# A change to a kernel

A Trainium2 kernel in raw Bass. Each change is traced through the code before it is run; then its result is given, and at the end why.

## The inputs

From the reference program:

~~~python
kernel_name = 'mk_metaformer_d2_conv_nchw128_r4_c515b0'
~~~

The reference program's inputs, by name, type and shape:

~~~text
x: float32 [4, 32, 28, 28]
L0_conv_w_shift1: float32 [32, 32, 1, 1]
L0_conv_w_add1: float32 [32, 32, 1, 1]
L0_conv_bn1_gamma: float32 [32]
L0_conv_bn1_beta: float32 [32]
L0_conv_bn1_mean: float32 [32]
L0_conv_bn1_var: float32 [32]
L0_conv_w_shift2: float32 [32, 32, 3, 3]
L0_conv_w_add2: float32 [32, 32, 3, 3]
L0_conv_bn2_gamma: float32 [32]
L0_conv_bn2_beta: float32 [32]
L0_conv_bn2_mean: float32 [32]
L0_conv_bn2_var: float32 [32]
L0_ffn_ffn_w1: float32 [33, 19, 32, 128]
L0_ffn_ffn_b1: float32 [33, 19, 128]
L0_ffn_ffn_w2: float32 [33, 19, 128, 32]
L0_ffn_ffn_b2: float32 [33, 19, 32]
L0_ffn_wq: float32 [33, 19, 32, 32]
L0_ffn_wk: float32 [33, 19, 32, 32]
L0_ffn_wv: float32 [33, 19, 32, 32]
L0_ffn_wo: float32 [33, 19, 32, 32]
L0_ffn_attn_mask: bool [33, 19]
L0_ffn_ffn_mask: bool [33, 19]
L1_conv_w1: float32 [32, 32, 3, 3]
L1_conv_b1: float32 [32]
L1_conv_w2: float32 [32, 32, 3, 3]
L1_conv_b2: float32 [32]
L1_conv_s_in: float32 [1]
L1_conv_s_a1: float32 [1]
L1_conv_s_a2: float32 [1]
L1_ffn_sigma: float32 [16]
L1_ffn_phi: float32 [1024, 16]
L1_ffn_M_u: float32 [4, 3, 32, 32]
L1_ffn_M_phi_plus: float32 [4, 16, 32, 32]
L1_ffn_M_phi_minus: float32 [4, 16, 32, 32]
L1_ffn_log_weights: float32 [4]
L1_ffn_gumbel: float32 [4]
~~~

## The kernel

This version passes the check below. Parts that the changes do not touch are left out, as marked.

~~~python
from contextlib import ExitStack, contextmanager
import concourse.bass as bass
from concourse import mybir
F32 = mybir.dt.float32
BF16 = mybir.dt.bfloat16
I32 = mybir.dt.int32
U32 = mybir.dt.uint32
U8 = mybir.dt.uint8
ALU = mybir.AluOpType
ACT = mybir.ActivationFunctionType
AX = mybir.AxisListType
ds = bass.ds
P = 128
NIMG, C, SIDE = 4, 32, 28
T = SIDE * SIDE
QU = T // 4
HT = T // 2
HROWS = SIDE // 2
PS_ = SIDE + 2
PADF = 904
EI = 98
NB, NOPS, HID = 33, 19, 128
STEPS = (4, 8)
WARM = dict(inputs=6, means=4, squares=2, deviations=3, scaled=4, sums=2, copies=9, evictions=3, shifts=1, relus=3, further=8, rises=2, weights=4, projections=8)
OPW = 1024
QT, NQ = 112, 7
NK = 16
NPH = T // 2
LEAD = NK * (NPH + 1) - 2 * NIMG * T
SCALED = (9, 25, 2)
MIXED_AT = (9, 18)
QC, Q0 = (4 * QT, 3 * QT), (0, 4 * QT)
PR = 4
ADDS = (5, 4)
ADDED = (0, 5, 9)
LE, LO = NPH + 127, NPH + 128
QE = NPH - 2 * P
MAGIC = 12582912.0
ROW = NPH + 16
SCALE = float(C) ** -0.5
SEGS = [(0, 49, 3), (49, 98, 2), (98, 196, 1), (196, 392, 0)]
PC = dict(g=0, be=2, mu=4, va=6, cb=8, sc=10, lw=13, gu=17, sg=21, n=25)
_c, CC = 0, {}
for _n, _w in (("bones", 128), ("vsel", 32), ("spread", 512), ("eps5", 1), ("eps6", 1), ("head", 0), ("ident", 128), ("nident", 128), ("sel1", 256), ("sel2", 256), ("corr", 128),
               ("perm", 128), ("zero", 128), ("ones", 128), ("dsel", 128), ("dmask", 1),
               ("iota", 4), ("blk4", NB), ("opw", NOPS)):
    CC[_n] = _c
    _c += _w
CC["n"] = _c
def on_scalar(c8, cg=0):
    return c8 in (1, 4, 6)
RG = 5
CQ = 8
NG = CQ + 9 * CQ
ON_ACT = [on_scalar(g % CQ) for g in range(NG)]
ACT_UPTO = [sum(ON_ACT[:g]) for g in range(NG + 1)]
DVE_UPTO = [g - a for g, a in enumerate(ACT_UPTO)]
@contextmanager
def far_unless(e, value, mark, align=False):
    n = e.bass.next_id()
    e.br_lt(value, 1, on_true=f"far_past_{n}", on_false=f"far_on_{n}").branch_hint(mark)
    with e.bass.body(f"far_on_{n}", valid_engines=[e.engine]):
        yield
        if align:
            e.addr_align(256, offset=0, max_nops=0)
        e.br(f"far_past_{n}")
    e.bass.switch_bb(f"far_past_{n}")
def further_steps(e, taken, step):
    with e.Fori(0, STEPS[0]):
        with e.If(taken() > 0):
            with e.Fori(0, STEPS[1]):
                c = taken()
                with e.If(c > 0):
                    step(c)
                e.nop()
        e.nop()
def active_steps(e, code, step, announced=(), align=False):
    def taken():
        return e.snap(code, min_val=0, max_val=4 * NB + 7)
    assert 2 + STEPS[0] * STEPS[1] >= NB
    with e.If(taken() > 0):
        step(taken())
        with e.If(taken() > 0):
            step(taken())
            if announced:
                with far_unless(e, taken(), announced[-1], align):
                    further_steps(e, taken, step)
            else:
                with e.If(taken() > 0):
                    further_steps(e, taken, step)
def build(nc, x, par, con, ws1, wa1c, wa1r, ws2, wa2c, wa2r, amt, fmt, fwa, fwb, aw,
          cw1, cw2, phe, pho, mpp, mpm, mu, out):
    with ExitStack() as ctx:
        def sb(name, shape, dt=F32):
            return ctx.enter_context(nc.sbuf_tensor(name, shape, dt))
        def sem(name):
            return ctx.enter_context(nc.semaphore(name))
        PS = ctx.enter_context(nc.psum_tensor("PS", [P, 8, 512], F32))
        X = sb("X", [P, T]); XN = sb("XN", [P, T])
        TMP = sb("TMP", [P, NIMG * PS_ * PS_])
        XC, SQ, SD, RS = (TMP[:, n * T:n * T + T] for n in range(4))
        SDC = sb("SDC", [P, QU]); RSC = sb("RSC", [P, QU]); Y1 = sb("Y1", [P, T])
        H1P = sb("H1P", [P, PADF]); S2P = sb("S2P", [P, PADF])
        Y2R = TMP[:, :].rearrange("p (b t) -> p b t", b=NIMG)
        X1 = sb("X1", [P, T]); HSUM = sb("H", [P, PS_ * SIDE]); H = HSUM[:, 0:T]
        pool_ = sb("pool_", [P, 2 * NQ * T + NK * (NPH + 1)])
        RING = pool_[:, LEAD:LEAD + RG * NIMG * T].rearrange("p (n b t) -> p n b t", n=RG, b=NIMG)
        HO = pool_[:, 0:NK * (NPH + 1)].rearrange("p (k t) -> p k t", k=NK)
        arena = pool_[:, NK * (NPH + 1):]
        HIDT = arena[:, 0:4 * T].rearrange("p (n t) -> p n t", n=8)
        UEV = arena[:, 0:4 * T].rearrange("p (n t) -> p n t", n=8)
        HE = sb("HE", [P, NK, NPH])
        QZ = sb("QZ", [P, 4, T])
        Y1R = QZ
        PAR = sb("PAR", [P, PC["n"]]); CON = sb("CON", [P, CC["n"]])
        WS1 = sb("WS1", [P, P]); DMK = sb("DMK", [P, 1]); CORRN = sb("CORRN", [P, C])
        VSEL2 = sb("VSEL2", [P, 2, C]); SPR2 = sb("SPR2", [P, 512])
        WA1 = sb("WA1", [P, CQ]); WA1R = sb("WA1R", [P, C])
        WS2 = sb("WS2", [P, 9, P]); WA2 = sb("WA2", [P, 9 * CQ]); WA2R = sb("WA2R", [P, 9 * C])
        BN = sb("BN", [P, 24])
        AMT = sb("AMT", [P, NOPS * NB], U8); FMT = sb("FMT", [P, NOPS * NB], U8)
        AMF = HSUM[:, 0:NOPS * NB]; KEYT = sb("KEYT", [P, NOPS * NB])
        LOOK = sb("LOOK", [P, NOPS * NB]); NEXT = sb("NEXT", [P, NOPS]); CAND = sb("CAND", [P, NOPS]); MX8 = sb("MX8", [P, 8])
        KMAX = sb("KMAX", [P, 1]); PREV = sb("PREV", [P, 1])
        TOK = sb("TOK", [P, 1]); KINT = sb("KINT", [P, 1], I32); PINT = sb("PINT", [P, 1], I32)
        W1R = sb("W1R", [P, HID + 1]); W2S = sb("W2S", [P, C + 1])
        B2C = sb("B2C", [P, 1])
        B1S = W2S[:, C:C + 1]; B2S = W1R[:, HID:HID + 1]
        W4R = sb("W4R", [P, 4, C])
        VT = sb("VT", [P, NIMG, NQ * C])
        TOPS = sb("TOPS", [P, NQ, NIMG]); REST = sb("REST", [P, NQ, NIMG])
        MB = sb("MB", [P, NQ, P], BF16); MROW = sb("MROW", [P, T], BF16)
        IDB = sb("IDB", [P, QT], BF16); MINUS = sb("MINUS", [P, QT], BF16)
        CEN = sb("CEN", [P, P])
        XS9 = Y1
        UT = WS2[:, 0:8, :]
        KEYS = Y1; QT_ = QZ[:, 0, :]
        NUM = RS; DEN = SD
        PT = arena[:, 0:PR * NIMG * QC[0]].rearrange("p (n b t) -> p n b t", n=PR, b=NIMG)
        RISE = arena[:, 0:2 * NIMG * HT].rearrange("p (n b t) -> p n b t", n=2, b=NIMG)
        APART = arena[:, 8 * HT:9 * HT]
        ACC = arena[:, PR * NIMG * QC[0]:(PR + 1) * NIMG * QC[0]].rearrange("p (b t) -> p b t", b=NIMG)
        CW1 = sb("CW1", [P, 9 * P]); CW2 = sb("CW2", [P, 9 * P])
        CQ1 = sb("CQ1", [P, 9 * P], BF16); CQ2 = sb("CQ2", [P, 9 * P], BF16)
        XQP = H1P[:, 0:PADF // 2].bitcast(BF16); HQP = H1P[:, PADF // 2:PADF].bitcast(BF16)
        WS1N = CQ2[:, 0:2 * C].bitcast(F32)
        WS2N = CQ1[:, 0:9 * 2 * C].bitcast(F32).rearrange("p (k m) -> p k m", k=9)
        NMG = sb("NMG", [P, 1])
        WMX = sb("WMX", [P, 2]); WRW = sb("WRW", [P, 2]); QS = sb("QS", [P, 24])
        MPP = sb("MPP", [P, 4, P]); MPM = sb("MPM", [P, 4, P]); MSC = sb("MSC", [P, 4, P])
        ASEG = sb("ASEG", [P, 2, 4, P]); MUR = sb("MUR", [P, 4, 96]); MUS = sb("MUS", [P, 4, 96])
        MUL = sb("MUL", [P, 4, C]); ULAG = QZ
        TAPS = sb("TAPS", [P, 2, 4, 8]); STK = sb("STK", [P, C])
        SCL = TMP[:, 0:64 * C].rearrange("p (o g i e) -> p o g i e", o=2, g=4, i=8)
        HDE = arena[:, 4 * T:4 * T + NK * P].rearrange("p (k t) -> p k t", k=NK)
        HDO = arena[:, 4 * T + NK * P:4 * T + NK * (2 * P + 1)].rearrange("p (k t) -> p k t", k=NK)
        UTD = TMP[:, 64 * C:64 * C + 2 * P].rearrange("p (c m) -> p c m", c=2)
        ENDS = XN[:, 0:NIMG * 28].rearrange("p (b t) -> p b t", b=NIMG)
        GMIX = XN[:, 128:256]
        WSM = sb("WSM", [P, 48]); WIX = sb("WIX", [P, 8], U32)
        UPZ = CW1[:, 0:2 + 1024]
        URV = CW2[:, 0:1024]
        def con_(name, w=None, rows=P):
            a = CC[name]
            return CON[0:rows, a:a + (w or P)]
        def par_(name, i=0, w=1):
            return PAR[:, PC[name] + i:PC[name] + i + w]
        def half(ap, h):
            return ap[:, h * HT:(h + 1) * HT]
        def quarter(ap, q):
            return ap[:, q * QU:(q + 1) * QU]
        def eighth(ap, e):
            return ap[:, e * EI:(e + 1) * EI]
        def rows(ap, h, dh=0, dw=0):
            v = ap[:, 0:PS_ * PS_].rearrange("p (a b) -> p a b", a=PS_)
            return v[:, h * HROWS + dh:h * HROWS + dh + HROWS, dw:dw + SIDE]
        def spans(ap, step):
            return bass.AP(ap.tensor, ap.offset, [ap.ap[0], [step, 2], [1, QE]])
        def bank(b, w=HT, rows_=slice(0, P)):
            return PS[rows_, b, 0:w]
        def window(tap):
            v = Y2R.rearrange("p b (r c) -> p b r c", r=PS_)
            return v[:, :, tap // 3:tap // 3 + SIDE, tap % 3:tap % 3 + SIDE]
        def inner(b0, h, n=2):
            v = Y2R.rearrange("p b (r c) -> p b r c", r=PS_)
            return v[:, b0:b0 + n, 1 + h * HROWS:1 + h * HROWS + HROWS, 1:1 + SIDE]
        def grid(ap):
            return ap.rearrange("p (a b) -> p a b", b=SIDE)
        SEL = {True: con_("sel1", 256).rearrange("p (c m) -> p c m", c=CQ),
               False: con_("sel2", 256).rearrange("p (c m) -> p c m", c=CQ)}
        def by_image(src, n, c0=0, w=None):
            return [(slice(32 * b, 32 * b + 32), bass.AP(src.tensor, c0 + 8 * n * b, [[32 * n, 4], [n, 8], [1, w or n]])) for b in range(NIMG)]
        s = {n: sem(n) for n in (
# ... lines 194 to 198 left out
            "read_on tok_mm tok_hid ffn_wa ffn_wb att_w ffn_h1 hid_act hid_dve ffn_out ffn_h bias_kept att_proj keys_done q_done v_proj v_done "
            "sc_rise sc_done rise_out top_go st_done top_step top_split top_rows row_dve exp_done acc_done den_done pv_done num_out den_out att_scaled att_wo att_h "
            "wmx_part wmx_rows wmx_row wmx_bc q_sc q_chain cq_chain cq_done x2_ready q_xin cc_done cv_relu cv_q x3_ready x3_sum "
            "wexp w_fill w_soft u_mixed w_chain sg_ready d_chain d_ready taps_in stacked g_scaled g_made g_out ends_zero ends_in lags_in ut_done ut_act ut_dve ut_diff strip_diff u_plain u_first u_done uev_act uev_sum uev_dve mix_done y_ready stored"
        ).split()}
        ctx.enter_context(nc.allow_non_contiguous_dma("weights' rows are short"))
        block = ctx.enter_context(nc.Block())
        @block.sync
        def _(sp):
# ... lines 208 to 232 left out
            sp.dma_start(SPR2[4:P, :], con[0:P - 4, CC["spread"]:CC["spread"] + 512]).then_inc(s["spread_in"], 16)
            assert LEAD >= 0 and NG % RG == 0
            sp.wait_ge(s["ring_free"], NG - 3)
            sp.dma_start(HO[:, :, :], bass.AP(pho.tensor, 0, [[1, P], [LO, NK], [1, NPH + 1]])).then_inc(s["strip_in"], 16)
# ... lines 237 to 240 left out
            def fetch():
# ... lines 242 to 247 left out
                with sp.If((c & 1) > 0):
                    sp.dma_start(W4R[:, :, :].rearrange("p i m -> p (i m)"),
                                 aw[ds(w, 1), :, :].broadcast_to([NIMG, C, 4 * C])).then_inc(s["att_w"], 16)
                    sp.reg_add(ops, ops, 1)
# ... lines 252 to 260 left out
            def step(c):
                sp.wait_ge(s["decided"], sp.snap(ops, min_val=1, max_val=2 * NB) + 1)
                sp.sem_inc(s["sp_woke"], 1)
                fetch()
# ... lines 265 to 277 left out
        def _(g):
            hd = CC["head"]
            g.dma_start(CON[:, 0:QU], con[:, 0:QU]).then_inc(s["con_mean"], 16)
            g.dma_start(CON[:, QU:hd], con[:, QU:hd]).then_inc(s["con_head"], 16)
            g.dma_start(CON[:, hd:], con[:, hd:]).then_inc(s["con_in"], 16)
            g.memset(H1P[:, :], 0.0).then_inc(s["pads"], 1)
            g.memset(S2P[:, :], 0.0).then_inc(s["pads"], 1)
# ... lines 285 to 329 left out
        def _(a):
            def squares():
                for h in range(2):
                    a.wait_ge(s["sx_cent"], h + 1)
                    a.activation(half(SQ, h), bank(4 + h), ACT.Square).then_inc(s["sx_sq"], 1)
            def deviations(k, eps):
                a.wait_ge(s["ln_var"], k + 1)
                w = EI if k else QU
                a.activation(SDC[:, 0:w], bank(2, w), ACT.Sqrt, bias=con_(eps, 1)).then_inc(s["ln_sd"], 1)
            def norm(k, eps):
                for h in range(2):
                    if k == 0:
                        a.wait_ge(s["ln_cent"], h + 1)
                    else:
                        a.wait_ge(s["ln_mean"], 2 * (k - k // 3) + h + 1)
                    a.activation(half(SQ, h), half(XC, h) if k == 0 else bank(h), ACT.Square).then_inc(s["ln_sq"], 1)
                deviations(k, eps)
            a.dma_start(half(X, 1), half(x, 1)).then_inc(s["x_low_in"], 16)
            a.wait_ge(s["con_head"], 16)
# ... lines 349 to 431 left out
            def step(c):
                with a.If((c & 1) > 0):
# ... lines 434 to 437 left out
                    a.activation(WSM[:, 44:45], con_("eps6", 1), ACT.Exp)
                    for j in range(NQ):
                        for p in range(2):
                            a.wait_ge(s["sc_rise"], k * 14 + (2 * j + p + 1))
# ... lines 442 to 445 left out
                    a.wait_ge(s["v_proj"], k + 1)
                    a.activation(VT[0:QT, :, :], PS[0:QT, 0:4, 0:C * NQ], ACT.Copy).then_inc(s["v_done"], 1)
                    def sums_out(ch):
                        a.wait_ge(s["pv_done"], k * 14 + (NQ * ch + NQ))
                        a.activation(NUM[:, Q0[ch]:Q0[ch] + QC[ch]], bank(6, QC[ch]), ACT.Copy).then_inc(s["num_out"], 1)
                    for st in range(2 * NQ):
                        ch = st // NQ
                        for pair in range(2):
                            u = 2 * st + pair
                            a.wait_ge(s["st_done"], k * 28 + (u + 1))
                            if st >= PR:
                                a.wait_ge(s["pv_done"], k * 14 + (st - PR + 1))
                                was, at = (st - PR) // NQ, (st - PR) % NQ
                                if at <= ADDS[was]:
                                    a.wait_ge(s["acc_done"], k * ADDED[2] + (ADDED[was] + max(at, 1)))
                            a.activation(PT[0:QT, st % PR, 2 * pair:2 * pair + 2, 0:QC[ch]],
                                         PS[0:QT, 2 * ((u + 2) % 3):2 * ((u + 2) % 3) + 2, 0:QC[ch]], ACT.Exp, scale=SCALE).then_inc(s["exp_done"], 1)
                        if st == NQ:
                            sums_out(0)
                    sums_out(1)
# ... lines 466 to 488 left out
            a.activation(WSM[:, 44:45], con_("eps6", 1), ACT.Sqrt)
            squares()
            deviations(2, "eps6")
            for i in range(2):
                for h in range(2):
# ... lines 494 to 513 left out
        def _(v):
            nln = 0
            nb = 1
            def bl(ins):
                nonlocal nb
                nb += 1
                ins.then_inc(s["bn_chain"], 1)
                v.wait_ge(s["bn_chain"], nb)
# ... lines 522 to 559 left out
            def wl(ins):
                nonlocal nw
                nw += 1
                ins.then_inc(s["w_chain"], 1)
                v.wait_ge(s["w_chain"], nw)
            def gates():
                v.wait_ge(s["par_in"], 80)
                wl(v.tensor_tensor(WSM[:, 0:4], par_("lw", 0, 4), par_("gu", 0, 4), ALU.add))
                v.tensor_reduce(WSM[:, 13:14], WSM[:, 0:4], AX.X, ALU.max).then_inc(s["bn_chain"], 1)
                v.wait_ge(s["bn_chain"], 1)
                wl(v.tensor_scalar(WSM[:, 4:8], WSM[:, 0:4], WSM[:, 13:14], None, ALU.subtract))
# ... lines 571 to 582 left out
            for g in range(CQ):
                if not ON_ACT[g]:
                    if g >= RG:
                        v.wait_ge(s["ring_free"], g - RG + 1)
# ... lines 587 to 595 left out
            v.wait_ge(s["cw_in"], 32)
            v.tensor_reduce(WMX[:, 0:1], CW1[:, :], AX.X, ALU.max, apply_absolute_value=True).then_inc(s["wmx_part"], 1)
            v.tensor_reduce(WMX[:, 1:2], CW2[:, :], AX.X, ALU.max, apply_absolute_value=True).then_inc(s["wmx_part"], 1)
            b4 = con_("blk4", NB, 1).unsqueeze(1).to_broadcast([1, NOPS, NB])
            kt = KEYT[0:1, :].rearrange("p (o b) -> p o b", o=NOPS)
            lk = LOOK[0:1, :].rearrange("p (o b) -> p o b", o=NOPS)
            def look_ahead():
                v.scalar_tensor_tensor(lk, b4, PREV[0:1, :], kt, ALU.is_lt, ALU.mult)
                v.drain()
                v.tensor_reduce(NEXT[0:1, :], lk, AX.X, ALU.max)
                v.drain()
                v.tensor_tensor(NEXT[0:1, :], NEXT[0:1, :], con_("opw", NOPS, 1), ALU.add)
                v.drain()
            def past():
                v.tensor_single_scalar(PINT[0:1, :], KINT[0:1, :], OPW - 4, ALU.bitwise_and)
                v.drain()
                v.tensor_copy(PREV[0:1, :], PINT[0:1, :])
                v.drain()
# ... lines 614 to 625 left out
            def ql(ins):
                nonlocal nq
                nq += 1
                ins.then_inc(s["q_chain"], 1)
                v.wait_ge(s["q_chain"], nq)
            def widest():
                v.wait_ge(s["wmx_rows"], 1)
                v.tensor_reduce(WRW[0:1, :], PS[0:1, 0, 0:256].rearrange("p (a b) -> p a b", a=2), AX.X, ALU.max).then_inc(s["wmx_row"], 1)
            def scales():
                v.wait_ge(s["wmx_bc"], 1)
                ql(v.tensor_scalar(QS[:, 0:2], PS[:, 1, 0:2], 1.0 / 127.0, None, ALU.mult))
                v.reciprocal(QS[:, 2:4], QS[:, 0:2]).then_inc(s["q_sc"], 1)
                ql(v.reciprocal(QS[:, 4:7], par_("sc", 0, 3)))
                ql(v.tensor_tensor(QS[:, 8:10], QS[:, 0:2], par_("sc", 0, 2), ALU.mult))
                ql(v.reciprocal(QS[:, 12:14], QS[:, 8:10]))
                ql(v.tensor_tensor(QS[:, 14:16], par_("cb", 0, 2), QS[:, 12:14], ALU.mult))
# ... lines 642 to 644 left out
            def box(step):
                if step == 0:
                    v.wait_ge(s["s2_ready"], 2)
                    v.tensor_tensor(hs, y2[:, :, 0:SIDE], y2[:, :, 1:1 + SIDE], ALU.add).then_inc(s["xs9_chain"], 1)
                else:
                    v.wait_ge(s["xs9_chain"], step)
                if step == 1:
                    v.tensor_tensor(hs, hs, y2[:, :, 2:2 + SIDE], ALU.add).then_inc(s["xs9_chain"], 1)
                if step == 2:
                    v.tensor_tensor(xs, hs[:, 0:SIDE, :], hs[:, 1:1 + SIDE, :], ALU.add).then_inc(s["xs9_chain"], 1)
                if step == 3:
                    v.tensor_tensor(xs, xs, hs[:, 2:2 + SIDE, :], ALU.add).then_inc(s["xs9_ready"], 1)
            nd = 0
            def dl(ins):
                nonlocal nd
                nd += 1
                ins.then_inc(s["d_chain"], 1)
# ... lines 662 to 677 left out
            def u_mixers(i):
                v.wait_ge(s["u_mixed"], i)
                if i == 0:
                    v.tensor_scalar(MUS[:, 0, :], MUR[:, 0, :], WSM[:, 24:25], None, ALU.mult).then_inc(s["u_mixed"], 1)
                else:
                    v.scalar_tensor_tensor(MUS[:, i, :], MUR[:, i, :], WSM[:, 24 + i:25 + i], MUS[:, i - 1, :],
                                           ALU.mult, ALU.add).then_inc(s["u_mixed"], 1)
            def quantised(i, step):
                src = (CW1, CW2)[i]
                if step == 0:
                    v.wait_ge(s["q_sc"], 1)
                    v.tensor_scalar(src[:, :], src[:, :], QS[:, 2 + i:3 + i], -128.0, ALU.mult, ALU.max).then_inc(s["cq_chain"], 1)
                if step == 1:
                    v.wait_ge(s["cq_chain"], 2 * i + 1)
                    v.tensor_scalar(src[:, :], src[:, :], 127.0, MAGIC, ALU.min, ALU.add).then_inc(s["cq_chain"], 1)
            def biases():
                ql(v.tensor_scalar(QS[:, 14:16], QS[:, 14:16], -2.0 ** 31, 2.0 ** 31, ALU.max, ALU.min))
                ql(v.tensor_scalar(QS[:, 16:18], QS[:, 14:16], MAGIC, -MAGIC, ALU.add, ALU.add))
                ql(v.tensor_tensor(QS[:, 18:20], QS[:, 14:16], QS[:, 14:16], ALU.mult))
                ql(v.tensor_scalar(QS[:, 18:20], QS[:, 18:20], 2.0 ** 44, None, ALU.is_lt))
                ql(v.tensor_tensor(QS[:, 16:18], QS[:, 16:18], QS[:, 14:16], ALU.subtract))
                ql(v.tensor_tensor(QS[:, 16:18], QS[:, 16:18], QS[:, 18:20], ALU.mult))
                ql(v.tensor_tensor(QS[:, 16:18], QS[:, 16:18], QS[:, 14:16], ALU.add))
                ql(v.tensor_tensor(QS[:, 10:12], QS[:, 16:18], QS[:, 8:10], ALU.mult))
            nk = 0
            def kl(ins):
                nonlocal nk
                nk += 1
                ins.then_inc(s["key_chain"], 1)
                v.wait_ge(s["key_chain"], nk)
# ... lines 708 to 717 left out
            for n in range(9 * CQ):
# ... lines 719 to 738 left out
                if n in (54, 56):
                    quantised(1, (n - 54) // 2)
                if not ON_ACT[g]:
                    v.wait_ge(s["ring_free"], g - RG + 1)
                    unit = RING[:, g % RG, :, :].rearrange("p b (r c) -> p b r c", r=SIDE)
# ... lines 744 to 757 left out
            def decide(count, b):
                v.wait_ge(s["row_done"], count)
                row = PS[0:1, b, ROW:ROW + NOPS]
                v.tensor_reduce(KMAX[0:1, :], row, AX.X, ALU.max)
                v.drain()
                v.scalar_tensor_tensor(CAND[0:1, :], row, KMAX[0:1, :], NEXT[0:1, :], ALU.is_equal, ALU.mult)
                v.drain()
                v.tensor_reduce(KMAX[0:1, :], CAND[0:1, :], AX.X, ALU.max)
                v.drain()
                v.tensor_copy(KINT[0:1, :], KMAX[0:1, :]).then_inc(s["decided"], 1)
                v.drain()
# ... lines 769 to 777 left out
            def residual():
                v.tensor_tensor(X[:, :], X1[:, :], H[:, :], ALU.add).then_inc(s["x2_ready"], 1)
# ... lines 780 to 788 left out
            def step(c):
# ... lines 790 to 794 left out
                with v.If((c & 1) > 0):
# ... lines 796 to 801 left out
                    v.tensor_copy(half(KEYS, 1), bank(3)).then_inc(s["keys_done"], 1)
                    for j in range(NQ):
                        for b in range(NIMG):
                            if b % 2 == 0:
# ... lines 806 to 818 left out
                    v.tensor_copy(part[2], REST[0:QT, :, :]).then_inc(s["top_split"], 1)
                    for ch in range(2):
                        v.wait_ge(s["top_rows"], k * 2 + ch + 1)
                        v.tensor_copy(MROW[:, Q0[ch]:Q0[ch] + QC[ch]], bank(6 + ch, QC[ch])).then_inc(s["row_dve"], 1)
                    def added(ch, i):
                        st, w = NQ * ch + i, QC[ch]
                        v.wait_ge(s["exp_done"], k * 28 + (2 * st + 2))
                        if i > 1:
                            v.wait_ge(s["acc_done"], k * ADDED[2] + (ADDED[ch] + i - 1))
                        v.tensor_tensor(ACC[0:QT, :, 0:w], PT[0:QT, (st - 1) % PR, :, 0:w] if i == 1 else ACC[0:QT, :, 0:w],
                                        PT[0:QT, st % PR, :, 0:w], ALU.add).then_inc(s["acc_done"], 1)
                    for i in range(1, ADDS[0] + 1):
                        added(0, i)
                    v.wait_ge(s["den_done"], k * 2 + 1)
                    v.tensor_copy(DEN[:, 0:QC[0]], bank(7, QC[0])).then_inc(s["den_out"], 1)
                    v.drain()
# ... lines 835 to 837 left out
                    v.wait_ge(s["num_out"], k * 2 + 1)
                    v.tensor_tensor(NUM[:, 0:QC[0]], NUM[:, 0:QC[0]], DEN[:, 0:QC[0]], ALU.mult).then_inc(s["att_scaled"], 1)
                    for i in range(2, ADDS[1] + 1):
                        added(1, i)
                    v.wait_ge(s["den_done"], k * 2 + 2)
                    v.reciprocal(DEN[:, QC[0]:T], bank(7, QC[1]))
                    v.drain()
# ... lines 845 to 865 left out
            def strip_step(g, odd):
                k = slice(4 * g, 4 * g + 4)
                if odd:
                    ins = v.tensor_tensor(HDO[:, k, :], HO[:, k, P:2 * P + 1], HO[:, k, 0:P + 1], ALU.subtract)
                else:
                    ins = v.tensor_tensor(HDE[:, k, :], HE[:, k, P:2 * P], HE[:, k, 0:P], ALU.subtract)
                ins.then_inc(s["strip_diff"], 1)
            def first_strips():
                v.wait_ge(s["strip_in"], 32)
                strip_step(0, 0)
                strip_step(0, 1)
            norm(2, X, lambda h: half(XN, h), None, first_strips)
            def hold(src, recip, low, high, tmp):
                ql(v.tensor_scalar(tmp, src, recip, low, ALU.mult, ALU.max))
                ql(v.tensor_scalar(tmp, tmp, high, MAGIC, ALU.min, ALU.add))
# ... lines 881 to 894 left out
            def summed():
                v.wait_ge(s["x3_ready"], 2)
                v.tensor_tensor(X1[:, :], X[:, :], RS[:, :], ALU.add).then_inc(s["x3_sum"], 1)
# ... lines 898 to 906 left out
            for u in range(64):
# ... lines 908 to 913 left out
                v.tensor_tensor(y[:, P:2 * P], low[:, QE:QE + P], y[:, P:2 * P], ALU.add).then_inc(s["uev_dve"], 1)
                if u % 16 in (4, 8) and u < 48:
                    strip_step(u // 16 + 1, u % 16 // 8)
                if SCALED[0] <= u < SCALED[1] and (u - SCALED[0]) % SCALED[2] == 0:
                    n = (u - SCALED[0]) // SCALED[2]
                    o, gg = n // 4, n % 4
# ... lines 920 to 933 left out
        def _(t):
            def mm(out_, lhsT, rhs, start=True, stop=True):
                return t.matmul(out_, lhsT, rhs, start=start, stop=stop, skip_group_check=True)
            def keep_warm(n, src=CON, b=3):
                for _ in range(n):
                    mm(bank(b, QU), src[:, 0:P], src[:, 0:QU])
            def token(col, by, b):
                mm(PS[0:1, b, ROW:ROW + 32], col, by).then_inc(s["row_done"], 1)
            def bridge(b=3):
                mm(bank(b, 1), con_("ident"), CON[:, 0:1])
            def spread(k, h, to):
                if k:
                    for e in range(4):
                        q = 2 * h + e // 2
                        by = SPR2[:, :] if e % 2 else con_("spread", 512)
                        last = mm(PS[:, to + h, EI * e:EI * e + EI], by[:, P * q:P * q + P], RSC[:, 0:EI])
                    return last
                for q in (2 * h, 2 * h + 1):
                    last = mm(PS[:, to + h, QU * (q % 2):QU * (q % 2) + QU], con_("spread", 512)[:, P * q:P * q + P], RSC[:, :])
                return last
            def norm(k, src, ready=None, summed=None):
# ... lines 955 to 958 left out
                for h in range(2):
# ... lines 960 to 963 left out
                    if summed:
                        last = mm(bank(h), CEN[:, :], half(summed, h), False, True)
                    else:
                        last = mm(bank(h), CEN[:, :] if k else con_("bones"), half(src, h))
                    last.then_inc(s["ln_mean"], 1)
                    if k == 1 and h == 0:
                        token(X1[:, 0:1], con_("ident", 32), 6)
                if k == 1:
                    mm(bank(4), CEN[:, :], half(X1, 0), True, False)
                elif k == 3:
                    keep_warm(WARM["squares"])
                else:
                    keep_warm(WARM["means"])
                for q in range(4):
                    if q % 2 == 0:
# ... lines 979 to 982 left out
            def variance(k, q):
                if k:
                    for e in range(2):
                        last = mm(PS[32 * q:32 * q + 32, 2, 0:EI], VSEL2[:, e, :], eighth(SQ, 2 * q + e), e == 0, e == 1)
                    return last
                return mm(PS[32 * q:32 * q + 32, 2, 0:QU], con_("vsel", C), quarter(SQ, q))
            def rest(k):
                if k == 1:
                    mm(bank(5), CEN[:, :], half(X1, 1), True, False)
                else:
                    keep_warm(WARM["deviations"])
                if k == 0:
                    t.wait_ge(s["con_head"], 16)
                t.wait_ge(s["ln_rs"], k + 1)
                for h in range(2):
                    spread(k, h, 0).then_inc(s["ln_bc"], 1)
            t.wait_ge(s["idle_src"], 1)
            keep_warm(WARM["inputs"], XC)
            t.wait_ge(s["con_mean"], 16)
            norm(0, X)
# ... lines 1003 to 1009 left out
            def group(g, fresh=False):
# ... lines 1011 to 1020 left out
                for h in range(2):
                    if first and h:
                        t.wait_ge(s["dve_unit"], DVE_UPTO[g + 1])
                    if second and h:
                        t.wait_ge(s["act_unit"], ACT_UPTO[g + 1])
                    for b in range(NIMG):
                        last = mm(PS[32 * b:32 * b + 32, 6 + h, 0:HT], SEL[ON_ACT[g]][:, g % CQ, :], half(RING[:, g % RG, b, :], h), fresh, False)
                        if final and 4 * h + b < 7:
                            last.then_inc(s["adder_done"], 1)
                last.then_inc(s["ring_free"], 1)
            t.wait_ge(s["con_in"], 16)
            t.wait_ge(s["y1_dve"], 1)
            keep_warm(WARM["evictions"], b=6)
            t.wait_ge(s["y1_ready"], 2)
            t.wait_ge(s["y1_dve"], 2)
            t.wait_ge(s["corr_in"], 1)
            for h in range(2):
                for b in range(NIMG):
                    mm(PS[32 * b:32 * b + 32, 6 + h, 0:HT], CORRN[C * h:C * h + C, :], half(Y1R[C * h:C * h + C, b, :], h), True, False)
            for g in range(CQ):
                group(g)
            keep_warm(WARM["shifts"], b=5)
            t.wait_ge(s["ws_rep"], 10)
            for tap in range(9):
                for h in range(2):
                    if tap == 0:
                        t.wait_ge(s["h1_ready"], h + 1)
                    for b in range(NIMG):
                        q = slice(32 * b, 32 * b + 32)
                        last = mm(grid(bank(b, HT, slice(64 * h, 64 * h + 64))), WS2[q, tap, 0:64],
                                  rows(H1P, h, tap // 3, tap % 3)[q], tap == 0, tap == 8)
            last.then_inc(s["c2_done"], 1)
            keep_warm(WARM["copies"], b=7)
            t.wait_ge(s["y2_ready"], 4)
            for h in range(2):
                for b in range(NIMG):
                    last = mm(grid(PS[32 * b:32 * b + 32, 4 + h, 0:HT]), CORRN[C * h:C * h + C, :], inner(b, h, 1)[C * h:C * h + C, 0, :, :])
                last.then_inc(s["s2_done"], 1)
            for n in range(9 * CQ):
                if n == 8:
                    t.wait_ge(s["wmx_part"], 2)
                    for i in range(2):
                        last = mm(PS[0:1, 0, 128 * i:128 * i + 128], WMX[:, i:i + 1], con_("ident"))
                    last.then_inc(s["wmx_rows"], 1)
                if n == 26:
                    t.wait_ge(s["wmx_row"], 1)
                    mm(PS[:, 1, 0:2], con_("ones", P, 1), WRW[0:1, :]).then_inc(s["wmx_bc"], 1)
                if n == 9 * CQ - 1:
                    t.wait_ge(s["xs9_ready"], 1)
                    for h in range(2):
                        mm(bank(6 + h), con_("ident"), half(XS9, h), False, False)
                group(CQ + n, n == 0)
            keep_warm(WARM["relus"])
            ffn_mark = t.mark_branch_hint_location()
            norm(1, X1, "x1_ready")
            t.wait_ge(s["ln_out"], 4)
            t.wait_ge(s["decided"], 1)
            code = t.alloc_register("t_code"); na = t.alloc_register("t_na"); nf = t.alloc_register("t_nf")
            t.load(code, KINT[0:1, 0:1], bass_reorder=False)
            t.reg_mov(code, t.snap(code) & (OPW - 1))
            t.reg_mov(na, 0); t.reg_mov(nf, 0)
            ops = t.alloc_register("t_ops")
            built = []
            t.reg_mov(ops, 0)
            exit_marks = []
            def step(c):
                if len(built) == 1:
                    exit_marks.append(t.mark_branch_hint_location())
                with (t.If((c & 1) > 0) if built else far_unless(t, c & 1, ffn_mark)):
                    k = t.snap(na, min_val=0, max_val=NB)
                    t.wait_ge(s["zeroed"], 4)
                    keep_warm(WARM["projections"])
                    t.wait_ge(s["att_w"], k * 16 + 16)
                    bridge()
                    for i in (1, 0):
                        for h in range(2):
                            for b in range(NIMG):
                                q = slice(32 * b, 32 * b + 32)
                                last = mm(bank(2 * i + h, HT, q), W4R[q, i, :], half(H, h)[q])
                            last.then_inc(s["att_proj"], 1)
                    def against(j, b, h):
                        q = slice(32 * b, 32 * b + 32)
                        return mm(PS[0:QT, 4 - 4 * h + b, 0:HT], QT_[q, QT * j:QT * j + QT], half(KEYS, 0)[q] if h else APART[q, :])
                    def rises(j, p):
                        if j:
                            t.wait_ge(s["rise_out"], k * 14 + (2 * j + p - 1))
                        elif p == 0:
                            t.wait_ge(s["q_done"], k * 2 + 1)
                            t.wait_ge(s["keys_done"], k * 3 + 2)
                        against(j, 2 * p, 0)
                        against(j, 2 * p + 1, 0).then_inc(s["sc_rise"], 1)
                    def values():
                        t.wait_ge(s["rise_out"], k * 14 + (2 * NQ - 1))
                        bridge(4)
                        keep_warm(WARM["rises"], b=4)
                        t.wait_ge(s["top_step"], k * 28 + 4 * NQ)
                        bridge(0)
                        for j in range(NQ):
                            for b in range(NIMG):
                                q = slice(32 * b, 32 * b + 32)
                                last = mm(PS[0:QT, b, C * j:C * j + C], H[q, QT * j:QT * j + QT], W4R[q, 2, :])
                        last.then_inc(s["v_proj"], 1)
                    rises(0, 0)
                    rises(0, 1)
                    for j in range(NQ):
                        if j == 0:
                            t.wait_ge(s["q_done"], k * 2 + 2)
                            t.wait_ge(s["keys_done"], k * 3 + 3)
                        for b in range(NIMG):
                            if j:
                                t.wait_ge(s["top_step"], k * 28 + (4 * j - 3 + b))
                            against(j, b, 1).then_inc(s["sc_done"], 1)
                            if b % 2 and j < NQ - 1:
                                rises(j + 1, b // 2)
                    values()
                    t.wait_ge(s["top_split"], k + 1)
                    for j in range(NQ):
                        last = mm(PS[:, 6 + j // 4, QT * (j % 4):QT * (j % 4) + QT], MB[0:QT, j, :], IDB[0:QT, :])
                        if j in (3, 6):
                            last.then_inc(s["top_rows"], 1)
                    def scores(st):
                        ch, i = st // NQ, st % NQ
                        for b in range(NIMG):
                            u = 2 * st + b // 2
                            if u >= 3 and b % 2 == 0:
                                t.wait_ge(s["exp_done"], k * 28 + (u - 2))
                            if u == 1 and b % 2 == 0:
                                t.wait_ge(s["v_done"], k + 1)
                            q = slice(32 * b, 32 * b + 32)
                            mm(PS[0:QT, 2 * ((u + 2) % 3) + b % 2, 0:QC[ch]], KEYS[q, QT * i:QT * i + QT], QT_[q, Q0[ch]:Q0[ch] + QC[ch]], True, False)
                        if st == 0:
                            t.wait_ge(s["row_dve"], k * 2 + 1)
                        if st == NQ:
                            t.wait_ge(s["row_dve"], k * 2 + 2)
                        for b in range(NIMG):
                            u = 2 * st + b // 2
                            q = slice(32 * b, 32 * b + 32)
                            last = mm(PS[0:QT, 2 * ((u + 2) % 3) + b % 2, 0:QC[ch]], MINUS[q, :], MROW[q, Q0[ch]:Q0[ch] + QC[ch]], False, True)
                            if b % 2:
                                last.then_inc(s["st_done"], 1)
                    def weigh(st):
                        ch, i = st // NQ, st % NQ
                        if st == 0:
                            t.wait_ge(s["row_dve"], k * 2 + 2)
                        if st == NQ:
                            t.wait_ge(s["num_out"], k * 2 + 1)
                            t.wait_ge(s["den_out"], k + 1)
                        t.wait_ge(s["exp_done"], k * 28 + (2 * st + 2))
                        def sums(of, start, stop):
                            for b in range(NIMG):
                                last = mm(bank(7, QC[ch], slice(32 * b, 32 * b + 32)), con_("ones", C, QT), of[0:QT, b, 0:QC[ch]], start, stop)
                            return last
                        if i > ADDS[ch]:
                            sums(PT[:, st % PR, :, :], i == ADDS[ch] + 1, False)
                        if i == NQ - 1:
                            t.wait_ge(s["acc_done"], k * ADDED[2] + ADDED[ch + 1])
                            sums(ACC, False, True).then_inc(s["den_done"], 1)
                        for b in range(NIMG):
                            last = mm(bank(6, QC[ch], slice(32 * b, 32 * b + 32)), VT[0:QT, b, C * i:C * i + C],
                                      PT[0:QT, st % PR, b, 0:QC[ch]], i == 0, i == NQ - 1)
                        last.then_inc(s["pv_done"], 1)
                    for st in range(2 * NQ):
                        scores(st)
                        if st:
                            weigh(st - 1)
                    weigh(2 * NQ - 1)
                    t.wait_ge(s["att_scaled"], k + 1)
                    for ch in range(2):
                        if ch:
                            t.wait_ge(s["num_out"], k * 2 + 2)
                        bridge()
                        for b in range(NIMG):
                            q = slice(32 * b, 32 * b + 32)
                            last = mm(bank(ch, QC[ch], q), W4R[q, 3, :], NUM[q, Q0[ch]:Q0[ch] + QC[ch]])
                        last.then_inc(s["att_wo"], 1)
                    token(NUM[0:C, 0:1], W4R[0:C, 3, :], 6)
                    keep_warm(WARM["sums"])
                    t.wait_ge(s["att_h"], k * 2 + 2)
                    t.reg_add(na, na, 1); t.reg_add(ops, ops, 1)
                with t.If((c & 2) > 0):
                    k = t.snap(nf, min_val=0, max_val=NB)
                    if not built:
                        keep_warm(WARM["weights"])
                    t.wait_ge(s["ffn_wa"], k * 16 + 16)
                    mm(PS[:, 7, 0:1], W1R[0:C, 0:HID], H[0:C, 0:1]).then_inc(s["tok_mm"], 1)
                    for h in range(2):
                        for b in range(NIMG):
                            u, q = 4 * h + b, slice(32 * b, 32 * b + 32)
                            if u == 6:
                                t.wait_ge(s["decided"], t.snap(ops, min_val=0, max_val=2 * NB) + 1)
                            if u == 7:
                                t.wait_ge(s["hid_act"], k * 5 + 1)
                            mm(bank(u % 7), W1R[q, 0:HID], half(H, h)[q]).then_inc(s["ffn_h1"], 1)
                        if h == 0:
                            t.wait_ge(s["ffn_wb"], k * 16 + 16)
                            t.wait_ge(s["tok_hid"], k + 1)
                            mm(PS[0:1, 7, ROW:ROW + C], TOK[:, 0:1], W2S[:, 0:C], True, False)
                            mm(PS[0:1, 7, ROW:ROW + C], W1R[0:C, HID:HID + 1], con_("ident", C, C), False, True).then_inc(s["row_done"], 1)
                    for h in range(2):
                        t.wait_ge(s["hid_act"], k * 5 + 2 * h + 3)
                        t.wait_ge(s["hid_dve"], k * 3 + 2 * h + 1)
                        for b in range(NIMG):
                            last = mm(PS[32 * b:32 * b + 32, 2 + h, 0:HT], W2S[:, 0:C], HIDT[:, 4 * h + b, :])
                        last.then_inc(s["ffn_out"], 1)
                    t.reg_add(nf, nf, 1); t.reg_add(ops, ops, 1)
                f, o = t.snap(nf, min_val=0, max_val=NB), t.snap(ops, min_val=1, max_val=2 * NB)
                built.append(o)
                if len(built) == 3:
                    keep_warm(WARM["further"])
                for h in range(2):
                    mm(bank(4 + h), CEN[:, :], half(X1, h), True, False)
                t.wait_ge(s["ffn_h"], f * 2 + 1)
                t.wait_ge(s["decided"], o + 1)
                t.sem_inc(s["read_on"], 1)
                t.load(code, KINT[0:1, 0:1], bass_reorder=False)
                t.reg_mov(code, t.snap(code) & (OPW - 1))
            active_steps(t, code, step, exit_marks, align=True)
            for h in range(2):
                mm(bank(4 + h), CEN[:, :], half(H, h), False, True).then_inc(s["sx_cent"], 1)
            t.wait_ge(s["sx_sq"], 2)
            for q in range(4):
                last = variance(2, q)
            last.then_inc(s["ln_var"], 1)
            rest(2)
            keep_warm(WARM["scaled"])
            t.wait_ge(s["cq_done"], 2)
            for i, (w, src) in enumerate(((CQ1, XQP), (CQ2, HQP))):
                for h in range(2):
                    for tap in range(9):
                        if h == 0 and tap in (0, 6):
                            t.wait_ge(s["cv_q" if i else "q_xin"], tap // 6 + 1)
                        last = mm(grid(bank(4 + h)), w[:, P * tap:P * tap + P], rows(src, h, tap // 3, tap % 3), tap == 0, tap == 8)
                    last.then_inc(s["cc_done"], 1)
                if i == 0:
                    t.wait_ge(s["ln_out"], 6)
                    t.wait_ge(s["x2_ready"], 1)
                    for h in range(2):
                        mm(bank(h), CEN[:, :], half(X, h), True, False)
            norm(3, X, "x3_ready", RS)
            def direct(a2):
                for lo, hi, sgm in SEGS:
                    for b in range(NIMG):
                        last = mm(PS[32 * b:32 * b + 32, 6 + a2, lo:hi], MUL[0:96, sgm, :],
                                  ULAG[0:96, b, a2 + 2 * lo:a2 + 2 * hi - 1:2], False, False)
                return last
            def turned(c, i):
                a0 = 1024 - 255 - c - 256 * i
                return mm(PS[:, 4 + c, P * i:P * i + P], URV[:, a0:a0 + 255:2], con_("ident"))
            t.wait_ge(s["ln_out"], 7)
            for c in range(2):
                turned(c, 0)
            t.wait_ge(s["ln_out"], 8)
            for c in range(2):
                for i in range(1, 3):
                    last = turned(c, i)
                last.then_inc(s["ut_done"], 1)
            t.wait_ge(s["strip_in"], 32)
            t.wait_ge(s["ut_act"], 1)
            def filtered(u):
                grp, b = u // 4, u % 4
                g, a2, odd = grp // 4, (grp // 2) % 2, grp % 2
                c = a2 ^ odd
                q = slice(32 * b, 32 * b + 32)
                high, low = 2 * (u % 3), 2 * (u % 3) + 1
                strips, shift = (HO, a2) if odd else (HE, 0)
                steps = HDO if odd else HDE
                if u == 2:
                    t.wait_ge(s["ut_dve"], 1)
                if u >= 3:
                    t.wait_ge(s["uev_act"], u - 2)
                for kk in range(4):
                    at = strips[:, 4 * g + kk, shift:]
                    mm(spans(PS[32 * kk:32 * kk + 32, high, :], QE), UT[:, 4 * c, q], spans(at, 2 * P), True, False)
                for kk in range(4):
                    at = strips[:, 4 * g + kk, shift:shift + QE]
                    last = mm(PS[32 * kk:32 * kk + 32, high, QE:2 * QE], UT[:, 4 * c + 2, q], at, False, False)
                last.then_inc(s["u_first"], 1)
                if u >= 3:
                    t.wait_ge(s["uev_dve"], u - 2)
                for kk in range(4):
                    at = strips[:, 4 * g + kk, P + shift:P + shift + QE]
                    mm(PS[32 * kk:32 * kk + 32, low, 0:QE], UT[:, 4 * c + 1, q], at, True, False)
                if b == 0 and a2 == 0:
                    t.wait_ge(s["strip_diff"], 2 * g + odd + 1)
                if u in (0, 4):
                    t.wait_ge(s["ut_diff"], u // 4 + 1)
                for kk in range(4):
                    at = steps[:, 4 * g + kk, shift:shift + P]
                    last = mm(PS[32 * kk:32 * kk + 32, low, QE:QE + P], UTD[:, c, q], at, False, False)
                last.then_inc(s["u_done"], 1)
            def mixed(grp):
                g, a2, odd = grp // 4, (grp // 2) % 2, grp % 2
                t.wait_ge(s["uev_dve"], 4 * grp + 4)
                for lo, hi, sgm in SEGS:
                    for b in range(4):
                        last = mm(PS[32 * b:32 * b + 32, 6 + a2, lo:hi], ASEG[:, odd, sgm, 32 * g:32 * g + 32],
                                  UEV[:, (4 * grp + b) % 8, lo:hi], grp in (0, 2) and lo == 0, False)
                last.then_inc(s["mix_done"], 1)
            def lag_blocks():
                t.wait_ge(s["stacked"], 3)
                t.wait_ge(s["g_scaled"], 8)
                for gg in range(4):
                    for to, j0, nj in ((6, 0, 3), (7, 3, 1)):
                        for lag in range(4):
                            i0 = 2 * j0 + lag // 2
                            last = mm(PS[32 * lag:32 * lag + 32, to, HT:HT + C * nj].rearrange("p (j e) -> p j e", j=nj), STK[:, :],
                                      SCL[:, lag % 2, gg, i0:i0 + 2 * nj - 1:2, :], False, False)
                last.then_inc(s["g_made"], 1)
            def last_samples():
                t.wait_ge(s["ends_in"], 256)
                for a2 in range(2):
                    for j in range(4):
                        for b in range(NIMG):
                            x0 = 12 - 4 * j + a2
                            mm(PS[32 * b:32 * b + 32, 6 + a2, 3 * P:NPH], GMIX[:, C * j:C * j + C], ENDS[:, b, x0:x0 + 15:2], False, False)
# ... lines 1336 to 1352 left out
def _constants():
# ... lines 1354 to 1363 left out
    for r in range(P):
        cg, b, c8 = r // 32, (r // 8) % 4, r % 8
        if not on_scalar(c8, cg):
            con[32 * b:32 * b + 32, CC["corr"] + r] = -1.0
            con[r, CC["dmask"]] = 1.0
# ... lines 1369 to 1382 left out
def _diag(w):
    import numpy as np
    z = np.zeros((NIMG, C, w.shape[1], NIMG, C), w.dtype)
    for b in range(NIMG):
        z[b, :, :, b, :] = w
    return z.reshape(P, w.shape[1], P)
def _layout(i):
# ... lines 1390 to 1392 left out
    co_of_bc = np.tile(np.arange(C), NIMG)
# ... lines 1394 to 1413 left out
    def mst(m):
        return m.reshape(4, 4, 4, C, C).transpose(2, 3, 0, 1, 4).reshape(P, 4, P)
    def conv(w):
        return _diag(w.reshape(C, C, 9).transpose(1, 2, 0)).reshape(P, 9 * P)
    return {
        "x": i["x"].reshape(P, T), "par": par, "con": _constants(),
        "ws1": _diag(i["L0_conv_w_shift1"].reshape(C, 1, C).transpose(2, 1, 0)).reshape(P, P),
        "wa1c": np.tile(i["L0_conv_w_add1"].reshape(C, C).T, (NIMG, 1)),
        "wa1r": i["L0_conv_w_add1"].reshape(C, C)[co_of_r],
        "ws2": ws2r,
        "wa2c": np.tile(wa2.transpose(1, 2, 0).reshape(C, 9 * C), (NIMG, 1)),
# ... lines 1425 to 1434 left out
def kernel(**inputs):
    import numpy as np
    import concourse.bacc as bacc
    from concourse.bass_utils import run_bass_kernel_spmd
    arrays = {k: np.ascontiguousarray(v) for k, v in _layout({k: np.asarray(v) for k, v in inputs.items()}).items()}
    nc = bacc.Bacc("TRN2", target_bir_lowering=False, num_devices=1)
    args = [nc.dram_tensor(f"in_{n}", a.shape, mybir.dt.from_np(a.dtype), kind="ExternalInput").ap() for n, a in arrays.items()]
    out = nc.dram_tensor("out_y", (P, T), F32, kind="ExternalOutput").ap()
    build(nc, *args, out)
    r = run_bass_kernel_spmd(nc, [{f"in_{n}": a for n, a in arrays.items()}], core_ids=[0])
    return r.results[0]["out_y"].reshape(NIMG, C, SIDE, SIDE)
~~~

## The check

Each version is built for the chip and then run in the instruction-level simulator with its race detector on. The run must end, and the outputs must be finite and agree with the reference within bounds. A version can fail by a data race, a semaphore race, a deadlock, NaN or inf, wrong values, a read of memory that it has not written, or a refusal by the build. The simulator fills memory that was never written with NaN and refuses most reads of bytes that still belong to an earlier tile.

## Change 1, to the kernel above

~~~diff
--- before.py
+++ after.py
@@ -21,7 +21,7 @@
 EI = 98
 NB, NOPS, HID = 33, 19, 128
 STEPS = (4, 8)
-WARM = dict(inputs=6, means=4, squares=2, deviations=3, scaled=4, sums=2, copies=9, evictions=3, shifts=1, relus=3, further=8, rises=2, weights=4, projections=8)
+WARM = dict(inputs=6, means=4, squares=2, deviations=3, scaled=4, sums=1, copies=9, evictions=3, shifts=1, relus=3, further=8, rises=2, weights=4, projections=8)
 OPW = 1024
 QT, NQ = 112, 7
 NK = 16
@@ -1170,30 +1170,37 @@
                             for b in range(NIMG):
                                 last = mm(bank(7, QC[ch], slice(32 * b, 32 * b + 32)), con_("ones", C, QT), of[0:QT, b, 0:QC[ch]], start, stop)
                             return last
-                        if i > ADDS[ch]:
+                        if i > ADDS[ch] and not (ch == 1 and i == NQ - 1):
                             sums(PT[:, st % PR, :, :], i == ADDS[ch] + 1, False)
+                        last_ch = ch == 1
                         if i == NQ - 1:
-                            t.wait_ge(s["acc_done"], k * ADDED[2] + ADDED[ch + 1])
-                            sums(ACC, False, True).then_inc(s["den_done"], 1)
+                            if last_ch:
+                                sums(PT[:, st % PR, :, :], False, True).then_inc(s["den_done"], 1)
+                                t.wait_ge(s["att_scaled"], k + 1)
+                            else:
+                                t.wait_ge(s["acc_done"], k * ADDED[2] + ADDED[ch + 1])
+                                sums(ACC, False, True).then_inc(s["den_done"], 1)
                         for b in range(NIMG):
                             last = mm(bank(6, QC[ch], slice(32 * b, 32 * b + 32)), VT[0:QT, b, C * i:C * i + C],
                                       PT[0:QT, st % PR, b, 0:QC[ch]], i == 0, i == NQ - 1)
                         last.then_inc(s["pv_done"], 1)
+                        if st == 2 * NQ - 2:
+                            t.wait_ge(s["acc_done"], k * ADDED[2] + ADDED[2])
+                            sums(ACC, False, False)
                     for st in range(2 * NQ):
                         scores(st)
                         if st:
                             weigh(st - 1)
                     weigh(2 * NQ - 1)
-                    t.wait_ge(s["att_scaled"], k + 1)
                     for ch in range(2):
                         if ch:
                             t.wait_ge(s["num_out"], k * 2 + 2)
-                        bridge()
+                            mm(PS[0:C, 3, 0:1], CON[:, 0:C], CON[:, 0:1])
+                            token(NUM[0:C, 0:1], W4R[0:C, 3, :], 6)
                         for b in range(NIMG):
                             q = slice(32 * b, 32 * b + 32)
                             last = mm(bank(ch, QC[ch], q), W4R[q, 3, :], NUM[q, Q0[ch]:Q0[ch] + QC[ch]])
                         last.then_inc(s["att_wo"], 1)
-                    token(NUM[0:C, 0:1], W4R[0:C, 3, :], 6)
                     keep_warm(WARM["sums"])
                     t.wait_ge(s["att_h"], k * 2 + 2)
                     t.reg_add(na, na, 1); t.reg_add(ops, ops, 1)
~~~

### Trace

1. The hunks, in order.
 - `WARM`: `sums` goes from 2 to 1, so one fewer `mm` into bank 3.
 - `weigh`, first guard: the `sums(PT...)` call is skipped for ch 1, i 6.
 - `weigh`, at i 6: ch 1 now sums PT with stop and increments `den_done`, then waits for `att_scaled`. Ch 0 keeps the old lines. Banks 6 and 7.
 - `weigh`, tail: at st 12 there is a wait for `acc_done`, then `sums(ACC, False, False)` into bank 7.
 - The `att_scaled` wait after `weigh(2 * NQ - 1)` is removed.
 - Output loop: `bridge()` goes. For ch 1 a small matmul into `PS[0:C, 3, 0:1]` and the `token` into bank 6 come first.
 - The `token` after the loop is removed (`row_done`).

2. Which trips of `weigh` change? NQ is 7, so st runs 0 to 13. Ch 1 is st 7 to 13, with i = st - 7. `ADDS = (5, 4)` and `ADDED = (0, 5, 9)`. At st 6 (ch 0, i 6), i > 5 gives `sums(PT, True, False)`, then the wait for 9k+5 and `sums(ACC, False, True)` with `den_done` 2k+1. That is unchanged. St 7 to 11 have i 0 to 4 and make no sums, as before.

3. Does the ch 1 denominator still add the same parts? At st 12, i 5: 5 > 4, so `sums(PT[12 % 4 = 0], True, False)` starts bank 7. After the PV matmuls, `sums(ACC, False, False)` accumulates. At st 13 the first guard is off and `sums(PT[1], False, True)` closes. The set is PT 12, ACC (st 7 to 11) and PT 13, each once. The old order was PT 12, PT 13, ACC. Only fp32 rounding order differs.

4. Could a `first_mm` between these clear bank 7? Between the start at st 12 and the close at st 13, PE issues PV into bank 6 and nothing else into bank 7, because `scores(13)` is issued before `weigh(12)`. Scores use banks 0 to 5. The zero region is one bank by its quadrants, so PV with start at bank 6 leaves bank 7 alone. The bits survive.

5. Is ACC complete when it is read early? `t.wait_ge(s["acc_done"], k * ADDED[2] + ADDED[2])` asks for 9k+9, the total after `added(1, 4)`. The call `added(1, 1)` is in a left-out part, but the old code waited for the same 9k+9 at st 13. ACC is not written again before the next attention.

6. Can the earlier `acc_done` wait deadlock? `added(1, 4)` has st 11 and waits for `exp_done` 28k+24. ScalarE at st 11 needs `pv_done` 14k+8 (weigh 7) and, with at 0, `acc_done` 9k+6. All of these precede weigh(12). VectorE reaches `added(1, 2)` to `added(1, 4)` after `den_done` 2k+1 and `num_out` 2k+1. These come from weigh(6) and from ScalarE after its st 7 exps. Exp 12 needs `pv_done` 14k+9 and exp 13 needs 14k+10, both made before weigh(12). No cycle.

7. Can the moved `att_scaled` wait deadlock? It stands in weigh(13). VectorE increments `att_scaled` after `num_out` 2k+1 and before `for i in range(2, ADDS[1] + 1)`. The ninth `acc_done`, already awaited at st 12, comes later on the same VectorE queue. So the wait is met without weigh(13).

8. Does the ch 0 projection still read scaled NUM? The wait is now before the last PV matmuls in PE's program order, hence before `mm(bank(ch, ...), W4R[q, 3, :], NUM[...])` and the token. The token reads `NUM[0:C, 0:1]`, a ch 0 column. Covered.

9. Does `den_done` 2k+2 fire too early? It is attached to the last of four ones-matmuls at st 13. MATMULs complete in program order, so the ACC sums and the other quadrants have landed. VectorE then reads `bank(7, QC[1])`. Until its `att_h` wait PE afterwards writes banks 6, 3, 0 and 1, so no collision on bank 7 arises. ACC reads are also finished by then.

10. The token lands in bank 6 at ROW = 408, columns 408 to 439. Does it cut into sums not yet evacuated? It follows `t.wait_ge(s["num_out"], k * 2 + 2)`, which ScalarE increments on the copy of `bank(6, QC[1])`. The copy is complete, so bank × quadrant is free. The next VectorE access is `decide`, held by `row_done`.

11. Bank 3 gets the small matmul, with M 32, K 128, N 1. `CON[:, 0:C]` is long loaded. Bank 3 last held scores of u 26: (26+2)%3 = 1, banks 2 and 3. Weigh(13) waits for `exp_done` 28k+28, so ScalarE has read it. Operands are fp32 in SBUF with output in PSUM: legal.

12. With the ch 0 bridge gone, is bank 0 safe? Its last scores are u 25 ((27)%3 = 0, banks 0 and 1), and exp 25 is within the 28 awaited. That wait also shows those row-tile writes complete before the projection. Each projection matmul writes its own quadrant q from row tile q. Nothing shares a bank × quadrant. The bridge result is read by no printed line.

13. What did the old last position of the token protect? It followed all projection matmuls, so `row_done` implied that W4R had been read. Now `row_done` may rise before the four ch 1 matmuls that read `W4R[q, 3, :]`. SP waits for `decided` at ops + 1, then `fetch()` loads W4R when `c & 1`. If VectorE calls `decide` before waiting for `att_wo` 2k+2, an attention-only step followed by another attention would let the DMA overtake those reads.

14. Can that be settled? When a step also has `c & 2`, SP's count includes the FFN decision, whose row PE makes later, so W4R is free. For an attention-only step it depends on where VectorE's `decide` stands relative to its `att_wo` waits, and on any wait in `fetch`. Both are in left-out lines (845 to 865, 242 to 247). In the old code the token came only after `att_wo` 2k+2, so a `decide` placed after that wait was the arrangement that cost nothing, and it would order W4R here too. No printed line shows the opposite.

15. Does moving `row_done` upset counts? It is still one increment per attention, in the same place among increments, all from PE. VectorE could wait for it earlier, once its `added` calls are done, without harm: the token needs ScalarE's `num_out`, VectorE's earlier `att_scaled` and the `acc_done` 9k+9 awaited at st 12. No new cycle.

16. `keep_warm(1)` instead of 2 only drops one write to bank 3, whose contents are not used.

17. Weighing: the accumulation, the waits and the bank reuse close on printed lines. The riskiest access is the ch 1 read of `W4R[q, 3, :]` after the token. It stays ordered if VectorE decides after `att_wo` 2k+2, which is likely but not printed. If it fails, it fails as a data race between SP's load of W4R and the last projection. The forecast is a pass, with that reservation.

Verdict before the run: it passes the check (chance of passing: 69 in 100).

### Result

The version passed the check. It also gave the right result on a Trainium2 chip.

## Why change 1 passed

A near version failed with a data race:

~~~text
PsumBankConflict: PSUM bank conflict (core 0): Activation READ(PS) and the earlier PE WRITE(PS) both use PSUM bank 6, partitions 0-31, and nothing orders them: the earlier instruction is PE instruction #1139 and engine Activation is only synchronized with PE instructions through #1134.
Prior Instruction I-6048 :  PE Matmult out=[dt.float32@PS_set+3480:[[4096, 1], [1, 32]]] in=[dt.float32@W4R_set+96:[[128, 32], [1, 32]], dt.float32@TMP_set+2352:[[3600, 32], [1, 1]]] start_tensor_calc=True stop_tensor_calc=True tile_size=(32, 32) tile_position=(0, 0)  update:S[row_done]++1
[cut]
~~~

From that version to this one:

~~~diff
--- before.py
+++ after.py
@@ -1197,10 +1197,9 @@
                             t.wait_ge(s["num_out"], k * 2 + 2)
                             mm(PS[0:C, 3, 0:1], CON[:, 0:C], CON[:, 0:1])
+                            token(NUM[0:C, 0:1], W4R[0:C, 3, :], 6)
                         for b in range(NIMG):
                             q = slice(32 * b, 32 * b + 32)
                             last = mm(bank(ch, QC[ch], q), W4R[q, 3, :], NUM[q, Q0[ch]:Q0[ch] + QC[ch]])
                         last.then_inc(s["att_wo"], 1)
-                        if ch == 0:
-                            token(NUM[0:C, 0:1], W4R[0:C, 3, :], 6)
                     keep_warm(WARM["sums"])
                     t.wait_ge(s["att_h"], k * 2 + 2)
~~~

The easiest place to break is bank 6 around the moved token. `token(NUM[0:C, 0:1], W4R[0:C, 3, :], 6)` writes columns 408 to 439 (ROW = 392 + 16) of bank 6, partition 0, in the quadrant of partitions 0-31. ScalarE's `sums_out(1)` copies `bank(6, QC[1])`, columns 0 to 335, from the same bank and quadrant. Disjoint columns do not help: the Trainium skill's PSUM rule keeps two engines apart by bank × 32-partition quadrant, and the message applies the same rule.

Here the token follows `t.wait_ge(s["num_out"], k * 2 + 2)`, the increment on that copy, so the copy is finished first.

The near version issued the token under `if ch == 0`, after the ch 0 projections and before that wait. Its message names the write at PS+3480 = 6 × 512 + 408, the `row_done` token, against an Activation read of bank 6. Activation is synchronized with PE only through #1134, while the token is #1139. #1134 is likely the last PV matmul carrying `pv_done`, with the four ch 0 projections between.

The denominator also holds. Bank 7 receives PT 12 with start, ACC after `acc_done` 9k+9, then PT 13 with stop and `den_done`. No other write to bank 7 falls between, and `att_scaled` is still awaited before NUM is projected.

The trace in hindsight. The forecast was right. Step 10 decided it: it found the token in bank 6 at column 408 and named the `num_out` 2k+2 wait, the line the near version's token ran ahead of. Steps 3, 4 and 7 close the reordered sums and the moved `att_scaled` wait. Steps 13 and 14 took up the ch 1 read of `W4R`, which step 17 called the riskiest access, and rested on left-out lines of VectorE's step and of `fetch`. The pass shows no race there on the steps this run took; whether an attention-only step followed by another attention was among them is not printed. The chip's right result comes from its own run.

To carry over. When a matmul into a shared PSUM bank is moved earlier, find the other engine's last read of that bank and quadrant, whatever its columns, and check that the matmul follows a wait that covers that read, such as one on its own increment.
